# A change to a kernel

A Trainium2 kernel in raw Bass. Each change is traced through the code before it is run; then its result is given, and at the end why.

## The inputs

From the reference program:

~~~python
kernel_name = 'mk_xattn_ffn_d4_seqx_r8_6f2d93'
~~~

The reference program's inputs, by name, type and shape:

~~~text
x: float32 [1, 1024, 128]
ctx_1024: float32 [1, 6404, 128]
mask_BxSxS2_bf1: bool [1, 1024, 6404]
L0_xattn_Wq: float32 [128, 128]
L0_xattn_bq: float32 [128]
L0_xattn_Wk: float32 [128, 128]
L0_xattn_bk: float32 [128]
L0_xattn_Wv: float32 [128, 128]
L0_xattn_bv: float32 [128]
L0_xattn_Wo: float32 [128, 128]
L0_xattn_bo: float32 [128]
L0_ffn_w_gate: float32 [128, 8]
L0_ffn_c_fc: float32 [8, 128, 384]
L0_ffn_c_proj: float32 [8, 192, 128]
L1_xattn_W_q: float32 [128, 128]
L1_xattn_b_q: float32 [128]
L1_xattn_W_k: float32 [128, 128]
L1_xattn_b_k: float32 [128]
L1_xattn_W_v: float32 [128, 128]
L1_xattn_b_v: float32 [128]
L1_xattn_W_out: float32 [128, 128]
L1_xattn_b_out: float32 [128]
L1_ffn_norm_w: float32 [128]
L1_ffn_router_w: float32 [128, 8]
L1_ffn_w1: float32 [8, 128, 256]
L1_ffn_w3: float32 [8, 128, 256]
L1_ffn_w2: float32 [8, 256, 128]
L2_xattn_Wq: float32 [128, 128]
L2_xattn_Wk: float32 [128, 128]
L2_xattn_Wv: float32 [128, 128]
L2_xattn_Wo: float32 [128, 128]
L2_ffn_router_w: float32 [128, 8]
L2_ffn_router_b: float32 [8]
L2_ffn_expert_up: float32 [8, 512, 128]
L2_ffn_expert_down: float32 [8, 128, 512]
L3_xattn_W_q: float32 [128, 128]
L3_xattn_b_q: float32 [128]
L3_xattn_W_k: float32 [128, 128]
L3_xattn_b_k: float32 [128]
L3_xattn_W_v: float32 [128, 128]
L3_xattn_b_v: float32 [128]
L3_xattn_W_o: float32 [128, 128]
L3_xattn_b_o: float32 [128]
L3_ffn_Wr: float32 [8, 128]
L3_ffn_br: float32 [8]
L3_ffn_Wl1: float32 [8, 128, 512]
L3_ffn_bl1: float32 [8, 512]
L3_ffn_Wl2: float32 [8, 256, 128]
L3_ffn_bl2: float32 [8, 128]
L3_ffn_biases_N: float32 [8]
~~~

## The kernel

This version passes the check below. Parts that the changes do not touch are left out, as marked.

~~~python
from contextlib import ExitStack
import concourse.bass as bass
from concourse import mybir
ALU = mybir.AluOpType
ACT = mybir.ActivationFunctionType
AX = mybir.AxisListType
F32 = mybir.dt.float32
F16 = mybir.dt.float16
U32 = mybir.dt.uint32
U16 = mybir.dt.uint16
U8 = mybir.dt.uint8
I32 = mybir.dt.int32
P = 128
D = 128
T = 1024
NT = T // P
KEYS = 6404
HEADS, DH = 16, 8
HG = 4
NG = HEADS // HG
ROWS = P // HG
QB = 512
NQB = T // QB
QT = QB // P
KT = -(-KEYS // P)
CH = 512
NCH = -(-KEYS // CH)
VC = DH + 1
M_ROW = 3 * DH
# ... lines 30 to 39 stand in the diff
FFN = [dict(fs=96, nk=2, gated=True, act=ACT.Silu, loops=1, alpha=1.0, beta=0.0),
       dict(fs=128, nk=2, gated=True, act=ACT.Silu, loops=2, alpha=1e-9, beta=1.0),
       dict(fs=128, nk=4, gated=False, act=ACT.Gelu, loops=1, alpha=1.0, beta=0.0),
       dict(fs=128, nk=2, gated=True, act=ACT.Silu, loops=1, alpha=0.0, beta=1.0)]
def keys_of(kt):
    return min(P, KEYS - kt * P)
def chunk_of(c):
    return min(CH, KEYS - c * CH)
class Count:
    def __init__(self, handle):
        self.handle, self.n = handle, 0
    def by(self, instruction, step=1):
        instruction.then_inc(self.handle, step)
        self.n += step
        return self.n
def build(nc, A, out):
    ctx = ExitStack()
    with ctx:
        def sb(name, shape, dt=F32):
            return ctx.enter_context(nc.sbuf_tensor(name, shape, dt))
        pe, act, dve, pool, sp = nc.tensor, nc.scalar, nc.vector, nc.gpsimd, nc.sync
        S = ctx.enter_context(nc.psum_tensor("scores", [P, 4, CH], F32))
        MX = ctx.enter_context(nc.psum_tensor("side", [P, SIDE, CH], F32))
        AV = ctx.enter_context(nc.psum_tensor("av", [P, CH], F32))
        MISC = MX[:, 2, :]
        ctxT = sb("ctxT", [P, KEYS])
        xs = sb("xs", [P, NT, D])
        xn = sb("xn", [P, NT, D])
        xnT = sb("xnT", [P, T])
        sq = sb("sq", [P, NT, D])
        stat = sb("stat", [P, 4, NT])
        KA = sb("KA", [P, KEYS], F16)
        KB = sb("KB", [P, KEYS], F16)
        V_all = sb("V_all", [P, KT, HEADS, VC])
        Vst = sb("Vst", [P, KT, HG, VC])
        Qst = sb("Qst", [P, NG, T], F16)
        QPa = sb("QPa", [P, HG, QB], F16)
        QPb = sb("QPb", [P, HG, QB], F16)
        prob = sb("prob", [P, RING, 2 * QB])
        kb32 = sb("kb32", [P, 2, CH])
        hi16 = sb("hi16", [P, 2, CH], F16)
        mpart = sb("mpart", [P, QT, HG, NCH])
        mm = sb("mm", [P, QT, HG])
        Mx = sb("Mx", [P, QT, HG, ROWS])
# ... lines 84 to 100 stand in the diff
        Wg = sb("Wg", [P, E])
        rbias = sb("rbias", [P, 2, E])
        normw = sb("normw", [P, D])
        b1 = sb("b1", [P, E, 4])
        msum = sb("msum", [P, PIECES])
        mflag = sb("mflag", [P, 2])
        mcount = sb("mcount", [P, 1], I32)
# ... lines 108 to 114 stand in the diff
        yacc = sq
        cwT = kb32[0:E].rearrange("p a c -> p (a c)")
        m8 = sq[:].rearrange("p t d -> p (t d)").bitcast(U8).rearrange("p (a r c) -> p a r c", a=4, r=2)
        m16 = xn[:].rearrange("p t d -> p (t d)").bitcast(F16).rearrange("p (a r c) -> p a r c", a=2, r=2)
        zs = o_tok
        lg = sb("lg", [P, NT, E])
        sel = sb("sel", [P, NT, E])
        top = sb("top", [P, NT, E])
        idx = sb("idx", [P, NT, E], U32)
        idf = sb("idf", [P, NT, E])
        msk = sb("msk", [P, NT, E])
        t1 = sb("t1", [P, NT, E])
# ... lines 127 to 143 stand in the diff
        mask_n, mask_read = [0, 0], {}
        side = {"n": 0, "bank": 0, "read": {}}
        def side_bank():
            side["bank"] = b = side["n"] % SIDE
            side["n"] += 1
            wait(pe, *side["read"].get(b, ("seq", 0)))
            return MX[:, b, :]
        def side_read(name):
            side["read"][side["bank"]] = (name, sem[name].n)
        def barrier():
            nc.all_engine_barrier(sems_to_clear=cleared)
            for c in sem.values():
                c.n = 0
            mask_n[:] = [0, 0]
            mask_read.clear()
            side.update(n=0, read={})
        def wait(eng, name, value=None):
            value = sem[name].n if value is None else value
            if value > 0:
                eng.wait_ge(sem[name].handle, value)
        def after(eng):
            wait(eng, "seq")
            return eng
        def step(instruction):
            sem["seq"].by(instruction)
# ... lines 169 to 175 stand in the diff
            f = FFN[l]
            nin = f["fs"] * f["nk"] * (2 if f["gated"] else 1)
            d_ffn[l].by(sp.dma_start(Fin[:, :, 0:nin], A[f"Fin{l}"]), 16)
            d_ffn[l].by(sp.dma_start(Fout[0:f["fs"], :, 0:f["nk"], :], A[f"Fout{l}"]), 16)
            d_ffn[l].by(sp.dma_start(Wg[:], A[f"Wg{l}"]), 16)
            if l == 1:
                d_ffn[l].by(sp.dma_start(normw[:], A["normw"].partition_broadcast(P)), 16)
            if l >= 2:
                d_ffn[l].by(sp.dma_start(rbias[:], A[f"rb{l}"].partition_broadcast(P)), 16)
            if l == 3:
                d_ffn[l].by(sp.dma_start(b1[:], A["b1"]), 16)
                d_ffn[l].by(sp.dma_start(b2[:], A["b2"]), 16)
        def loaded(eng, c):
            eng.wait_ge(c.handle, c.n)
        for dst, src in ((xs, A["x"].rearrange("(t p) d -> p t d", p=P)), (cst, A["cst"]),
                         (ident, A["ident"]), (upper, A["upper"]), (ones, A["ones"])):
# ... lines 192 to 200 stand in the diff
        pool.memset(Vst[:], 0.0)
        dve.memset(oS[:], 0.0)
        barrier()
        def broadcast(ap, shape):
            return ap.broadcast_to(shape)
        def norm(dst, src, eps, centre=True, weight=None):
            full = [P, NT, D]
            cur = src
            if centre:
# ... lines 210 to 212 left out
                cur = dst
# ... lines 214 to 217 left out
            step(after(dve).reciprocal(stat[:, 3, :], stat[:, 2, :]))
            step(after(dve).tensor_tensor(dst[:], cur[:], broadcast(stat[:, 3, :].unsqueeze(2), full), ALU.mult))
            if weight is not None:
                step(after(dve).tensor_tensor(dst[:], dst[:], broadcast(weight[:].unsqueeze(1), full), ALU.mult))
        def transpose_tiles(dst, tile_of):
            for b in range(NQB):
                after(pe)
                for t in range(QT):
                    last = pe.transpose(S[:, b, t * P:(t + 1) * P], tile_of(b * QT + t), ident[:])
# ... lines 227 to 242 stand in the diff
            slot = i % 2
            load, conv = f"mload{2 * kind + slot}", f"mconv{kind}"
            wait(sp, conv, i - 1)
            sem[load].by(sp.dma_start(m8[0:n, kind, slot, 0:w], src), 16)
            wait(pool, load)
            wait(pool, *mask_read.get((kind, slot), ("seq", 0)))
            sem[conv].by(pool.tensor_scalar(m16[0:n, kind, slot, 0:w], m8[0:n, kind, slot, 0:w], 1.0, MASKED,
                                            ALU.subtract, ALU.mult))
            wait(pe, conv)
            return m16[0:n, kind, slot, 0:w]
        def read_by(kind, name):
            mask_read[kind, (mask_n[kind] - 1) % 2] = (name, sem[name].n)
        ITEMS = [(qt, c, h) for qt in range(QT) for c in range(NCH) for h in range(HG)]
        def max_product(i, K, QPn, qb, masked, tile):
# ... lines 257 to 261 left out
            bank = side_bank()[:, 0:w]
            ins = pe.matmul(bank, QPn[:, h, qt * P:(qt + 1) * P], K[:, c * CH:c * CH + w],
                            start=True, stop=not masked)
            if masked:
                ins = pe.matmul(bank, bigI[:], tile[0], start=False, stop=True)
            sem["mxs"].by(ins)
            if masked:
                read_by(1, "mxs")
            wait(dve, "mxs")
            sem["mxr"].by(dve.tensor_reduce(mpart[:, qt, h, c:c + 1], bank, AX.X, ALU.max))
            side_read("mxr")
        def phase(l, probs, ready_q, K, QP, nxt, kprep, pending, store_o, ring, qb, masked):
            softmax = l != 2
            items = []
            if nxt is not None and softmax:
                items = ITEMS
            mtile = [None]
            done = 0
            group_done = {}
# ... lines 281 to 296 stand in the diff
                if masked and half == 0:
                    mask16["tile"] = mask_tile(0, A["maskT"][kt * P:kt * P + n, qb * QB:(qb + 1) * QB], n, QB)
                r = ring["n"]
                ring["n"] += 1
                wait(pe, "exp", r - 1)
                if kt == 0 and half == 0:
                    wait(pe, "qready", ready_q)
                for i in range(2):
                    bank = S[0:n, 2 * (r % 2) + i, :]
                    ins = pe.matmul(bank, K[:, kt * P:kt * P + n], QP[:, 2 * half + i, :], start=True, stop=not masked)
                    if masked:
                        ins = pe.matmul(bank, bigI[0:n, 0:n], mask16["tile"], start=False, stop=True)
                sem["score"].by(ins)
                if masked:
                    read_by(0, "score")
                wait(act, "score")
                wait(act, "av", ring["owner"][r % RING])
                sem["exp"].by(act.activation(
                    probs[0:n, r % RING, :], S[0:n, 2 * (r % 2):2 * (r % 2) + 2, :].rearrange("p a b -> p (a b)"),
                    ACT.Exp if softmax else ACT.Sigmoid, scale=SCALE))
                group_done[2 * kt + half] = (sem["exp"].n, r)
            def attend(kt):
                n = keys_of(kt)
                wait(pe, "exp", group_done[2 * kt + 1][0])
                if kt == 0:
                    wait(pe, "avout")
                    wait(pe, "vstage")
                for h in range(HG):
                    slot = group_done[2 * kt + h // 2][1] % RING
                    ins = pe.matmul(AV[ROWS * h:ROWS * h + VC, :], Vst[0:n, kt, h, :],
                                    probs[0:n, slot, (h % 2) * QB:(h % 2) * QB + QB],
                                    start=kt == 0, stop=kt == KT - 1)
                sem["av"].by(ins)
                for half in range(2):
                    ring["owner"][group_done[2 * kt + half][1] % RING] = sem["av"].n
# ... lines 332 to 336 left out
            for kt in range(KT + LAG):
                if kt < KT:
                    scores(kt, 0)
                    maxima(4 * kt + 2)
                    scores(kt, 1)
                    maxima(4 * kt + 3)
                    if kt == LAG - 1:
                        for p in pending:
                            p()
                        pending.clear()
                if kt >= LAG:
                    attend(kt - LAG)
# ... lines 349 to 355 stand in the diff
                wait(act, "av", av_end)
                wait(act, "otr")
                sem["avout"].by(act.activation(oS[:], AV[:], ACT.Copy))
                wait(pe, "avout")
                bank = side_bank()
                for qt in range(QT):
                    ins = pe.transpose(bank[:, qt * P:(qt + 1) * P], oS[:, qt * P:(qt + 1) * P], ident[:])
                sem["otr"].by(ins)
                wait(dve, "otr")
                o = bank.rearrange("p (q h c) -> p q h c", q=QT, h=HG)
                dst = store_o()
                if softmax:
                    wait(dve, "ostore")
                    if masked:
                        sem["dvs"].by(dve.tensor_scalar(rden[:], o[:, :, :, DH], 1e-30, None, ALU.max))
                        wait(dve, "dvs")
                        sem["dvs"].by(dve.reciprocal(rden[:], rden[:]))
                    else:
                        sem["dvs"].by(dve.reciprocal(rden[:], o[:, :, :, DH]))
                    wait(dve, "dvs")
                    sem["ostore"].by(dve.tensor_tensor(dst, o[:, :, :, 0:DH],
                                                         broadcast(rden[:].unsqueeze(3), [P, QT, HG, DH]), ALU.mult))
                else:
                    sem["ostore"].by(dve.tensor_copy(dst, o[:, :, :, 0:DH]))
                side_read("ostore")
            av_end = sem["av"].n
            pending.append(output)
        def finish_max(QPn, masked):
            wait(dve, "mxr")
            sem["dvs"].by(dve.tensor_reduce(mm[:], mpart[:], AX.X, ALU.max))
            wait(dve, "dvs")
            wait(dve, "mtr")
            if masked:
                sem["dvs"].by(dve.tensor_scalar(mm[:], mm[:], M_LEAST * M_SCALE, None, ALU.max))
                wait(dve, "dvs")
            sem["dvs"].by(dve.tensor_scalar(Mx[:, :, :, M_ROW], mm[:], -1.0 / M_SCALE, None, ALU.mult))
            wait(pe, "dvs")
            bank = side_bank()
            for qt in range(QT):
                ins = pe.transpose(bank[:, qt * P:(qt + 1) * P], Mx[:, qt, :, :].rearrange("p h r -> p (h r)"), ident[:])
            sem["mtr"].by(ins)
            wait(dve, "mtr")
            wait(dve, "mxs")
            for h in range(HG):
                rows = slice(ROWS * h, ROWS * h + ROWS)
                sem["qready"].by(dve.tensor_tensor(QPn[rows, h, :], QPn[rows, h, :], bank[rows, :], ALU.add))
            side_read("qready")
        def fill(QPn, g, qb):
            flat = Qst[:].rearrange("p g t -> p (g t)")
            for h in range(HG):
                rows = slice(ROWS * h, ROWS * h + ROWS)
                sem["qready"].by(dve.tensor_copy(QPn[rows, h, :], flat[rows, bass.ds(g * T + qb * QB, QB)]))
        def stage_v(g):
            src = V_all[:].rearrange("p k h c -> p k (h c)")
            dst = Vst[:].rearrange("p k h c -> p k (h c)")
            w = HG * VC
            full = KT - 1
# ... lines 413 to 458 stand in the diff
            with nc.Fori(0, NG - 1) as g:
                group(l, g, False, masked)
# ... lines 461 to 476 stand in the diff
            sem["dvs"].by(dve.tensor_scalar(mflag[:, 1:2], mflag[:, 0:1], 257.0 * n, None, ALU.is_ge))
            wait(pe, "dvs")
            bank = side_bank()
            sem["msum"].by(pe.matmul(bank[:, 0:1], ones[:], mflag[:, 1:2], start=True, stop=True))
            wait(dve, "msum")
            sem["ostore"].by(dve.tensor_copy(mcount[:], bank[:, 0:1]))
            side_read("ostore")
        def masked_groups():
# ... lines 485 to 497 stand in the diff
                n = keys_of(kt)
                last = pe.matmul(MISC[:, 0:HEADS * VC], ones[0:n, :], V_all[0:n, kt, :, :].rearrange("p h c -> p (h c)"),
                                 start=kt == 0, stop=kt == KT - 1)
            step(last)
            mean = MISC[:, 0:HEADS * VC].rearrange("p (h c) -> p h c", h=HEADS)[:, :, 0:DH]
            step(after(dve).tensor_scalar(vmean[:].rearrange("p (h c) -> p h c", h=HEADS), mean, 1.0 / KEYS, None, ALU.mult))
            step(after(dve).tensor_scalar(rowany[:], rowany[:], -1.0, 1.0, ALU.mult, ALU.add))
            for t in range(NT):
                step(after(dve).scalar_tensor_tensor(o_tok[:, t, :], vmean[:], rowany[:, t:t + 1], o_tok[:, t, :],
                                                     ALU.mult, ALU.add))
            barrier()
        def attention(l):
# ... lines 510 to 566 stand in the diff
                with nc.If(n == P):
                    groups(l, False)
                with nc.Else():
# ... lines 570 to 575 stand in the diff
                for t in range(QT):
                    tt = b * QT + t
                    last = pe.matmul(MX[:, b, t * P:(t + 1) * P], xnT[:, tt * P:(tt + 1) * P], w["o"][:],
                                     start=True, stop=True)
                step(last)
            for b in range(NQB):
                src = MX[:, b, :].rearrange("p (t d) -> p t d", d=D)
                part = xs[:, b * QT:(b + 1) * QT, :]
                step(after(dve).tensor_tensor(part, part, src, ALU.add))
            step(after(dve).tensor_tensor(xs[:], xs[:], broadcast(w["r"][:, 1, :].unsqueeze(1), [P, NT, D]), ALU.add))
            barrier()
        def route(l):
            f = FFN[l]
            full = [P, NT, E]
            L = MISC[:, 0:NT * E].rearrange("p (t e) -> p t e", e=E)
            after(pe)
            for t in range(NT):
                last = pe.matmul(L[:, t, :], xnT[:, t * P:(t + 1) * P], Wg[:], start=True, stop=True)
# ... lines 594 to 603 left out
            for t in range(NT):
                last = dve.max(top[:, t, :], by[:, t, :])
            step(last)
            after(dve)
            for t in range(NT):
                last = dve.max_index(idx[:, t, :], top[:, t, :], by[:, t, :])
# ... lines 610 to 622 left out
            step(after(dve).scalar_tensor_tensor(r1[:, 0, :], r1[:, 2, :], f["beta"], r1[:, 1, :], ALU.mult, ALU.add))
            step(after(dve).reciprocal(r1[:, 1, :], r1[:, 0, :]))
            if l == 0:
                step(after(dve).memset(cum[:, 0, :], 0.0))
                for t in range(NT - 1):
                    step(after(dve).tensor_tensor(cum[:, t + 1, :], cum[:, t, :], msk[:, t, :], ALU.add))
                flat = [a[:].rearrange("p t e -> p (t e)") for a in (msk, cum)]
                after(pe)
                pe.matmul(MISC[:, 0:NT * E], upper[:], flat[0], start=True, stop=False)
                step(pe.matmul(MISC[:, 0:NT * E], ones[:], flat[1], start=False, stop=True))
# ... lines 633 to 651 stand in the diff
            def finish(unit, k, b, hbuf):
                bank = MX[:, unit % 2, :]
                wait(pe, "hready")
                wait(pe, "yread", QT * (unit - 1))
# ... lines 656 to 662 stand in the diff
                for t in range(QT):
                    tt = b * QT + t
                    wait(dve, "yread", sem["yread"].n - QT)
# ... lines 666 to 672 stand in the diff
                    for j in range(nk):
                        sides = ([j, nk + j] if gated else [j])
# ... lines 675 to 681 stand in the diff
                        wait(act, "y", unit - 1)
                        bias = b1Cur[:, k, j:j + 1] if l == 3 else 0.0
                        if gated:
                            wait(act, "hready", n_act - 1)
                            sem["hact"].by(act.activation(gA[0:fs, q, :], S[0:fs, 2 * q, :], f["act"], bias=bias))
                            wait(dve, "hact")
                            if l == 3:
                                ins = dve.scalar_tensor_tensor(hT[0:fs, hb, j, :], S[0:fs, 2 * q + 1, :],
                                                               b1Cur[:, k, nk + j:nk + j + 1], gA[0:fs, q, :],
                                                               ALU.add, ALU.mult)
                            else:
                                ins = dve.tensor_tensor(hT[0:fs, hb, j, :], S[0:fs, 2 * q + 1, :], gA[0:fs, q, :],
                                                        ALU.mult)
                        else:
                            ins = act.activation(hT[0:fs, hb, j, :], S[0:fs, 2 * q, :], f["act"])
                        sem["hready"].by(ins)
                        n_act += 1
                    if todo:
                        todo.pop(0)()
                    ready = sem["hready"].n
                    def later(unit=unit, k=k, b=b, hb=hb):
# ... lines 703 to 713 stand in the diff
            norm(xn, xs, 1e-5)
            if l == 1:
                state = zs
                step(after(dve).tensor_copy(zs[:], xn[:]))
            for loop in range(f["loops"]):
                if l == 1:
                    norm(xn, zs, 1e-6, centre=False, weight=normw)
                transpose_tiles(xnT, lambda t: xn[:, t, :])
                route(l)
                if l == 3:
                    for b in range(NQB):
                        after(pe)
                        for t in range(QT):
                            last = pe.transpose(S[0:E, b, t * P:(t + 1) * P], cw[:, b * QT + t, :], ident[:])
                        step(last)
                        step(after(dve).tensor_copy(cwT[:, b * CH:(b + 1) * CH], S[0:E, b, :]))
                    for b in range(NQB):
                        after(pe)
                        for t in range(QT):
                            tt = b * QT + t
                            last = pe.matmul(S[:, b, t * P:(t + 1) * P], cwT[:, tt * P:(tt + 1) * P], b2[:],
                                             start=True, stop=True)
                        step(last)
                        step(after(dve).tensor_copy(yacc[:, b * QT:(b + 1) * QT, :],
                                                    S[:, b, :].rearrange("p (t d) -> p t d", d=D)))
# ... lines 739 to 746 stand in the diff
        zeros = sb("zeros", [P, P])
        pool.memset(zeros[:], 0.0)
        for eng in (pe, act, dve, pool):
            loaded(eng, d_const)
        barrier()
        for l in range(4):
            load_ffn(l)
            if l < 3:
# ... lines 755 to 757 left out
            barrier()
        d_out.by(sp.dma_start(out.rearrange("(t p) d -> p t d", p=P), xs[:]), 16)
        loaded(sp, d_out)
def _layout(i):
# ... lines 762 to 765 left out
    a["mask"] = np.asarray(i["mask_BxSxS2_bf1"])[0].view(np.uint8)
    a["maskT"] = a["mask"].T
    a["ctxT"] = np.asarray(i["ctx_1024"])[0].T
    names = [("L0_xattn_", "Wq bq Wk bk Wv bv Wo bo"), ("L1_xattn_", "W_q b_q W_k b_k W_v b_v W_out b_out"),
             ("L2_xattn_", "Wq - Wk - Wv - Wo -"), ("L3_xattn_", "W_q b_q W_k b_k W_v b_v W_o b_o")]
    def stack(w):
        s = np.zeros((D, NG, HG, 4, DH), f)
        s[:, :, :, 0:3, :] = w.reshape(D, NG, HG, 1, DH)
# ... lines 774 to 783 stand in the diff
    a["Fout0"] = n["L0_ffn_c_proj"].reshape(E, 2, 96, D).transpose(2, 0, 1, 3)
    a["Wg0"] = n["L0_ffn_w_gate"]
    a["Fin1"] = np.concatenate([n["L1_ffn_w1"], n["L1_ffn_w3"]], axis=2).transpose(1, 0, 2)
    a["Fout1"] = n["L1_ffn_w2"].reshape(E, 2, P, D).transpose(2, 0, 1, 3)
    a["Wg1"] = n["L1_ffn_router_w"]
    a["normw"] = n["L1_ffn_norm_w"]
    a["Fin2"] = n["L2_ffn_expert_up"].transpose(2, 0, 1)
    a["Fout2"] = n["L2_ffn_expert_down"].transpose(0, 2, 1).reshape(E, 4, P, D).transpose(2, 0, 1, 3)
    a["Wg2"] = n["L2_ffn_router_w"]
    a["rb2"] = np.stack([n["L2_ffn_router_b"], np.zeros(E, f)])
    a["Fin3"] = n["L3_ffn_Wl1"].transpose(1, 0, 2)
    a["Fout3"] = n["L3_ffn_Wl2"].reshape(E, 2, P, D).transpose(2, 0, 1, 3)
    a["Wg3"] = n["L3_ffn_Wr"].T
    a["rb3"] = np.stack([n["L3_ffn_br"], n["L3_ffn_biases_N"]])
# ... lines 798 to 805 stand in the diff
    a["iota"] = np.arange(E, dtype=f)
    return {k: np.ascontiguousarray(v) for k, v in a.items()}
def kernel(**inputs):
    import concourse.bacc as _bacc
    from concourse import mybir as _mybir
    from concourse.bass_utils import run_bass_kernel_spmd as _run
    nc = _bacc.Bacc("TRN2", target_bir_lowering=False, num_devices=1)
    arrays, args = {}, {}
# ... lines 814 to 820 left out
~~~

## The check

Each version is built for the chip and then run in the instruction-level simulator with its race detector on. The run must end, and the outputs must be finite and agree with the reference within bounds. A version can fail by a data race, a semaphore race, a deadlock, NaN or inf, wrong values, a read of memory that it has not written, or a refusal by the build. The simulator fills memory that was never written with NaN and refuses most reads of bytes that still belong to an earlier tile. The race detector takes semaphore waits and drains, with what follows from them, as order. Queue order serves between TensorE's matmuls and transposes, except in the row-tile case below; on another engine it does not order a compute instruction's write after an earlier compute instruction's read, whatever the distance. It also counts as data races, when nothing orders them, two engines on one PSUM bank and 32-partition quadrant, reads included; two matmuls from different row tiles of one tiling mode into one bank and quadrant; and two Pool instructions in which different Q7 cores both read or both write the same 16 partitions, the cores being counted from each operand's start partition. A wait on an engine's compute instruction covers its earlier compute instructions. Most reads of SBUF or PSUM bytes last written under another tensor's name are refused, padding included.

## Change 1, to the kernel above

~~~diff
--- before.py
+++ after.py
@@ -30,10 +30,12 @@
 M_SCALE = 64.0
 SCALE = float(DH) ** -0.5
 E = 8
+EU = 4
 CAPACITY = 512
 MASKED = 32768.0
 M_LEAST = -16384.0
-PIECES = 4
+PIECES = 8
+CTX_PIECES = [(0, 2), (2, 6), (6, 10), (10, NCH)]
 RING = 4
 SIDE = 3
 LAG = 1
@@ -84,17 +86,17 @@
         oS = sb("oS", [P, QB])
         rden = sb("rden", [P, QT, HG])
         o_tok = sb("o_tok", [P, NT, D])
-        cst = sb("cst", [P, 5])
+        cst = sb("cst", [P, 3])
         ident = sb("ident", [P, P])
         upper = sb("upper", [P, P])
         ones = sb("ones", [P, P])
         iota = sb("iota", [P, E])
-        aw = [dict(q=sb(f"Wq{i}", [P, NG, P]), k=sb(f"Wk{i}", [P, NG, P]), v=sb(f"Wv{i}", [P, P]),
-                   o=sb(f"Wo{i}", [P, P]), b=sb(f"bqk{i}", [P, 2, NG]), r=sb(f"bvo{i}", [P, 2, P]))
+        aw = [dict(q=sb(f"Wq{i}", [P, NG, P]), k=sb(f"Wk{i}", [P, P]), v=sb(f"Wv{i}", [P, P]),
+                   o=sb(f"Wo{i}", [P, P]), b=sb(f"bq{i}", [P, NG]), bk=sb(f"bk{i}", [P, 1]), r=sb(f"bvo{i}", [P, 2, P]))
               for i in range(2)]
-        WkCur = sb("WkCur", [P, P])
-        bCur = sb("bCur", [P, 2])
-        bq = sb("bq", [P, 2, 2, NG])
+        bq = sb("bq", [P, 2, NG])
+        lo16 = sb("lo16", [P, 2, CH], F16)
+        kparts = nc.dram_tensor("kparts", [2, 2, P, KEYS], F16, kind="Internal").ap()
         Fin = sb("Fin", [P, E, 512])
         Fout = sb("Fout", [P, E, 4, D])
         FinCur = sb("FinCur", [P, 2, 512])
@@ -108,7 +110,7 @@
         rowany = sb("rowany", [P, NT])
         vmean = sb("vmean", [P, D])
         bigI = sb("bigI", [P, P], F16)
-        b1Cur = sb("b1Cur", [P, 2, 4])
+        b1Cur = sb("b1Cur", [P, EU, 4])
         b2 = sb("b2", [E, D])
         hT = prob[:].rearrange("p r (k c) -> p (r k) c", c=CH).rearrange("p (a b) c -> p a b c", a=2)
         gA = kb32
@@ -127,17 +129,18 @@
         t2 = sb("t2", [P, NT, E])
         cum = sb("cum", [P, NT, E])
         cw = sb("cw", [P, NT, E])
-        cwCur = sb("cwCur", [P, NT, 2])
+        cwCur = sb("cwCur", [P, NT, EU])
         r1 = sb("r1", [P, 3, NT])
-        names = ["seq", "score", "exp", "av", "mxs", "mxr", "kproj", "ksplit", "kstack", "qready", "ostore",
-                 "vstage", "wcur", "avout", "otr", "dvs", "mtr", "proj", "evac", "stack", "h", "hact", "hready",
-                 "y", "yread", "cur", "mload0", "mload1", "mload2", "mload3", "mconv0", "mconv1", "msum"]
+        names = ["seq", "score", "exp", "av", "mxs", "mxr", "qproj", "qsplit", "qstack", "kproj", "kcopy", "ksplit", "kput0", "kput1", "kget", "qready", "ostore",
+                 "vstage", "avout", "otr", "dvs", "mtr", "proj", "evac", "stack", "h", "hact", "hready",
+                 "y", "yread", "cur", "cwcur", "mload0", "mload1", "mload2", "mload3", "mconv0", "mconv1", "msum"]
         handles = [ctx.enter_context(nc.semaphore("s_" + n)) for n in names]
         sem = {n: Count(h) for n, h in zip(names, handles)}
         cleared = range(min(h.num for h in handles), max(h.num for h in handles) + 1)
         assert len(cleared) == len(handles)
         d_const = Count(ctx.enter_context(nc.semaphore("d_const")))
-        d_ctx = Count(ctx.enter_context(nc.semaphore("d_ctx")))
+        d_ctx = [Count(ctx.enter_context(nc.semaphore(f"d_ctx{i}"))) for i in range(len(CTX_PIECES))]
+        d_stack = [Count(ctx.enter_context(nc.semaphore(f"d_stack{i}"))) for i in range(4)]
         d_attn = [Count(ctx.enter_context(nc.semaphore(f"d_attn{i}"))) for i in range(4)]
         d_ffn = [Count(ctx.enter_context(nc.semaphore(f"d_ffn{i}"))) for i in range(4)]
         d_out = Count(ctx.enter_context(nc.semaphore("d_out")))
@@ -169,7 +172,7 @@
         def load_attn(l):
             w = aw[l % 2]
             for dst, src in ((w["q"], A[f"Wq{l}"]), (w["k"], A[f"Wk{l}"]), (w["v"], A[f"Wv{l}"]),
-                             (w["o"], A[f"Wo{l}"]), (w["b"], A[f"bqk{l}"])):
+                             (w["o"], A[f"Wo{l}"]), (w["b"], A[f"bq{l}"]), (w["bk"], A[f"bk{l}"])):
                 d_attn[l].by(sp.dma_start(dst[:], src), 16)
             d_attn[l].by(sp.dma_start(w["r"][:], A[f"bvo{l}"].partition_broadcast(P)), 16)
         def load_ffn(l):
@@ -192,9 +195,13 @@
             d_const.by(sp.dma_start(dst[:], src), 16)
         d_const.by(sp.dma_start(iota[:], A["iota"].partition_broadcast(P)), 16)
         load_attn(0)
-        d_ctx.by(sp.dma_start(ctxT[:], A["ctxT"]), 16)
-        gam, bet, gamQ, betQ, rowc = (cst[:, i:i + 1] for i in range(5))
+        for d, (a, b) in zip(d_ctx, CTX_PIECES):
+            part = slice(a * CH, min(b * CH, KEYS))
+            d.by(sp.dma_start(ctxT[:, part], A["ctxT"][:, part]), 16)
+        gamma, beta, rowc = (cst[:, i:i + 1] for i in range(3))
         for buf in (QPa, QPb):
+            pool.memset(buf[:], 0.0)
+        for buf in (KA, KB):
             pool.memset(buf[:], 0.0)
         pool.memset(Mx[:], 0.0)
         pool.memset(V_all[:, :, :, DH:VC], 1.0)
@@ -227,16 +234,46 @@
                 step(last)
             step(after(act).activation(dst[:, 0:CH], S[:, 0, :], ACT.Copy))
             step(after(dve).tensor_copy(dst[:, CH:T], S[:, 1, :]))
-        def split_chunk(i, dst, w, lhsT, rhs, bias_b, bias_g, gamma, beta, psum, combine, free, ready):
-            free(pe)
-            sem["kproj"].by(pe.matmul(psum[:, 0:w], lhsT, rhs, start=True, stop=True))
+        def stack_q(l, i):
+            g, qb = i // NQB, i % NQB
+            cols = slice(qb * QB, (qb + 1) * QB)
+            psum = S[:, i % 4, :]
+            wait(pe, "qsplit", i - 3)
+            sem["qproj"].by(pe.matmul(psum, aw[l % 2]["q"][:, g, :], xnT[:, cols], start=True, stop=True))
+            wait(act, "qproj")
+            wait(act, "qstack", i - 1)
+            act.activation(hi16[:, i % 2, :], psum, ACT.Identity, bias=bq[:, 1, g:g + 1], scale=gamma)
+            sem["qsplit"].by(act.activation(kb32[:, i % 2, :], psum, ACT.Identity, bias=bq[:, 0, g:g + 1], scale=beta))
+            wait(dve, "qsplit")
+            sem["qstack"].by(dve.tensor_tensor(Qst[:, g, cols], kb32[:, i % 2, :], hi16[:, i % 2, :], ALU.add))
+        def project_k(l, c, sub):
+            w = chunk_of(c)
+            cols = slice(c * CH, c * CH + w)
+            slot, used = c % 2, 32 * (c // 2)
+            bias = aw[l % 2]["bk"][:]
+            bank = side_bank()[:, 0:w]
+            sem["kproj"].by(pe.matmul(bank, aw[l % 2]["k"][:], ctxT[:, cols], start=True, stop=True))
             wait(act, "kproj")
-            wait(act, "kstack", ready[0] + i - 1)
-            act.activation(hi16[:, i % 2, 0:w], psum[:, 0:w], ACT.Identity, bias=bias_g, scale=gamma)
-            ins = act.activation(kb32[:, i % 2, 0:w], psum[:, 0:w], ACT.Identity, bias=bias_b, scale=beta)
-            sem["ksplit"].by(ins)
-            wait(combine, "ksplit")
-            sem["kstack"].by(combine.tensor_tensor(dst, kb32[:, i % 2, 0:w], hi16[:, i % 2, 0:w], ALU.add))
+            wait(act, f"kput{slot}", used)
+            wait(act, "ksplit", c - 1)
+            act.activation(hi16[:, slot, 0:w], bank, ACT.Identity, bias=bias)
+            sem["kcopy"].by(act.activation(kb32[:, slot, 0:w], bank, ACT.Identity, bias=bias))
+            side_read("kcopy")
+            wait(sub, "kcopy")
+            wait(sub, f"kput{slot}", used)
+            sem["ksplit"].by(sub.tensor_tensor(lo16[:, slot, 0:w], kb32[:, slot, 0:w], hi16[:, slot, 0:w], ALU.subtract))
+            wait(sp, "kcopy")
+            wait(sp, "ksplit")
+            for part, buf in enumerate((hi16, lo16)):
+                sem[f"kput{slot}"].by(sp.dma_start(kparts[l % 2, part, :, cols], buf[:, slot, 0:w]), 16)
+        def put_k():
+            wait(sp, "kput0")
+            wait(sp, "kput1")
+        def get_stack(dst, l, g, count):
+            for h in range(HG):
+                for block, part in enumerate((0, 0, 1)):
+                    row = ROWS * h + DH * block
+                    count.by(sp.dma_start(dst[row:row + DH, :], kparts[l % 2, part, bass.ds(g * HG * DH + h * DH, DH), :]), 16)
         def mask_tile(kind, src, n, w):
             i = mask_n[kind]
             mask_n[kind] += 1
@@ -281,16 +318,8 @@
             def max_item(i):
                 if i == 0:
                     wait(pe, "qready", nxt[3])
-                    wait(pe, "kstack", nxt[2])
+                    wait(pe, "kget", nxt[2])
                 max_product(i, nxt[0], nxt[1], 1 - qb, masked, mtile)
-            def prep_item(c):
-                w = chunk_of(c)
-                def free(eng):
-                    if c == 0:
-                        wait(eng, "wcur")
-                split_chunk(c, KB[:, c * CH:c * CH + w], w, WkCur[:], ctxT[:, c * CH:c * CH + w],
-                            bCur[:, 0:1], bCur[:, 1:2], gam, bet, side_bank(), pool, free, (0,))
-                side_read("ksplit")
             mask16 = {}
             def scores(kt, half):
                 n = keys_of(kt)
@@ -349,7 +378,7 @@
                 if kt < KT:
                     maxima(4 * kt + 4)
                 if kprep and kt >= 3 and (kt - 3) % 3 == 0 and (kt - 3) // 3 < NCH:
-                    prep_item((kt - 3) // 3)
+                    project_k(l + 1, (kt - 3) // 3, pool)
                 if kt == KT - 1 and items:
                     finish_max(nxt[1], masked)
             def output():
@@ -413,46 +442,59 @@
             pool.tensor_copy(dst[:, 0:full, :], src[:, 0:full, bass.ds(g * w, w)])
             n = keys_of(full)
             sem["vstage"].by(pool.tensor_copy(dst[0:n, full, :], src[0:n, full, bass.ds(g * w, w)]))
-        def stage_w(l, g):
-            flat = aw[l % 2]["k"][:].rearrange("p g c -> p (g c)")
-            sem["wcur"].by(pool.tensor_copy(WkCur[:], flat[:, bass.ds(g * P, P)]))
-            for j in range(2):
-                sem["wcur"].by(pool.tensor_copy(bCur[:, j:j + 1], bq[:, 1, j, bass.ds(g, 1)]))
         def group(l, g, last, masked=False):
-            softmax = l != 2
             ring = {"n": 0, "owner": [0] * RING}
             pending = []
             stage_v(g)
             if not last:
-                stage_w(l, g + 1)
+                get_stack(KB, l, g + 1, sem["kget"])
             fill(QPb, g, 1)
             q1 = sem["qready"].n
             def store(qb):
                 def at():
                     return o_tok[:, qb * QT:(qb + 1) * QT, bass.ds(g * ROWS, ROWS)].rearrange("p q (h c) -> p q h c", h=HG)
                 return at
-            phase(l, prob, 0, KA, QPa, (KA, QPb, 0, q1), not last, pending, store(0), ring, 0, masked)
+            phase(l, prob, 0, KA, QPa, (KA, QPb, 0, q1), last and l < 3, pending, store(0), ring, 0, masked)
             ready = sem["qready"].n
             nxt = None
             if not last:
                 wait(dve, "score")
                 fill(QPa, g + 1, 0)
-                nxt = (KB, QPa, NCH, sem["qready"].n)
+                nxt = (KB, QPa, sem["kget"].n, sem["qready"].n)
             phase(l, prob, ready, KA, QPb, nxt, False, pending, store(1), ring, 1, masked)
             for p in pending:
                 p()
             if not last:
                 wait(dve, "score")
-                wait(dve, "kstack")
+                wait(dve, "kget")
                 step(dve.tensor_copy(KA[:], KB[:]))
+            elif l < 3:
+                put_k()
             barrier()
-        def first_max(masked):
+        VJ = -(-KT // 4)
+        def project_v(l, j):
+            bank = side_bank()
+            tiles = range(4 * j, min(4 * j + 4, KT))
+            for kt in tiles:
+                n = keys_of(kt)
+                ins = pe.matmul(bank[0:n, (kt % 4) * P:(kt % 4 + 1) * P], ctxT[:, kt * P:kt * P + n],
+                                aw[l % 2]["v"][:], start=True, stop=True)
+            sem["proj"].by(ins)
+            wait(act, "proj")
+            for part in ([t for t in tiles if keys_of(t) == P], [t for t in tiles if keys_of(t) < P]):
+                if part:
+                    a, k, n = part[0], len(part), keys_of(part[0])
+                    src = bank[0:n, (a % 4) * P:(a % 4 + k) * P].rearrange("p (k h c) -> p k h c", k=k, h=HEADS)
+                    sem["evac"].by(act.activation(V_all[0:n, a:a + k, :, 0:DH], src, ACT.Copy))
+            side_read("evac")
+        def first_max(l, masked):
             tile = [None]
+            every = len(ITEMS) // VJ
             for i in range(len(ITEMS)):
                 if i == 0:
                     wait(pe, "qready")
-                    wait(pe, "kstack")
-                    wait(pe, "evac")
+                if not masked and i % every == 0 and i // every < VJ:
+                    project_v(l, i // every)
                 max_product(i, KA, QPa, 0, masked, tile)
             finish_max(QPa, masked)
         def groups(l, masked):
@@ -461,16 +503,15 @@
             group(l, NG - 1, True, masked)
         def sum_mask():
             n = KEYS * T // P // 2 // PIECES
-            assert n == KEYS and 257 * n < 1 << 24
+            assert n * 2 * PIECES * P == KEYS * T and 257 * n < 1 << 24
             flat = A["mask"].rearrange("(p r) k -> p (r k)", p=P)
+            both = prob[:].rearrange("p (a r) c -> p a (r c)", a=2).bitcast(U16)
             for i in range(PIECES):
-                buf = KB[:] if i % 2 else prob[:].rearrange("p r c -> p (r c)").bitcast(F16)[:, 0:n]
+                buf = both[:, i % 2, 0:n]
                 wait(sp, "msum", i - 1)
-                load = sem[f"mload{i % 2}"]
-                load.by(sp.dma_start(buf.bitcast(U8), flat[:, 2 * i * n:2 * (i + 1) * n]), 16)
+                sem[f"mload{i % 2}"].by(sp.dma_start(buf.bitcast(U8), flat[:, 2 * i * n:2 * (i + 1) * n]), 16)
                 wait(act, f"mload{i % 2}")
-                sem["msum"].by(act.activation(buf.bitcast(U16), buf.bitcast(U16), ACT.Copy,
-                                              accum_out=msum[:, i:i + 1]))
+                sem["msum"].by(act.activation(buf, buf, ACT.Copy, accum_out=msum[:, i:i + 1]))
             wait(dve, "msum")
             sem["dvs"].by(dve.tensor_reduce(mflag[:, 0:1], msum[:], AX.X, ALU.min))
             wait(dve, "dvs")
@@ -485,13 +526,13 @@
             step(after(dve).tensor_scalar(bigI[:], ident[:], MASKED, None, ALU.mult))
             fill(QPa, 0, 0)
             for t in range(NT):
-                u8 = KB[:].bitcast(U8)[:, 0:KEYS]
+                u8 = prob[:].rearrange("p r c -> p (r c)").bitcast(U8)[:, 0:KEYS]
                 wait(sp, "msum", t)
                 sem["mload0"].by(sp.dma_start(u8, A["mask"][t * P:(t + 1) * P, :]), 16)
                 wait(dve, "mload0")
                 sem["msum"].by(dve.tensor_reduce(rowany[:, t:t + 1], u8, AX.X, ALU.max))
             barrier()
-            first_max(True)
+            first_max(0, True)
             barrier()
             groups(0, True)
             for kt in range(KT):
@@ -510,57 +551,39 @@
             w = aw[l % 2]
             norm(xn, xs, 1e-5)
             transpose_tiles(xnT, lambda t: xn[:, t, :])
-            loaded(dve, d_attn[l])
-            for side, const, factors in ((0, 0.0, (betQ, gamQ)), (1, rowc, (bet, gam))):
-                for j, factor in enumerate(factors):
-                    step(after(dve).tensor_scalar(bq[:, side, j, :], w["b"][:, side, :], const, factor, ALU.add, ALU.mult))
             for eng in (pe, act, dve, pool):
                 loaded(eng, d_attn[l])
-                loaded(eng, d_ctx)
-            barrier()
-            def run(i, dst, n, lhsT, rhs, side, g):
-                def free(eng):
-                    wait(eng, "ksplit", i - 3)
-                split_chunk(i, dst, n, lhsT, rhs, bq[:, side, 0, g:g + 1], bq[:, side, 1, g:g + 1],
-                            gam if side else gamQ, bet if side else betQ, S[:, i % 4, :], dve, free, (0,))
-            i = 0
-            for g in range(NG):
-                for qb in range(NQB):
-                    run(i, Qst[:, g, qb * QB:(qb + 1) * QB], QB, w["q"][:, g, :], xnT[:, qb * QB:(qb + 1) * QB], 0, g)
-                    i += 1
-            for c in range(NCH):
-                n = chunk_of(c)
-                run(i, KA[:, c * CH:c * CH + n], n, w["k"][:, 0, :], ctxT[:, c * CH:c * CH + n], 1, 0)
-                i += 1
-            for j in range(-(-KT // 4)):
-                tiles = range(4 * j, min(4 * j + 4, KT))
-                wait(pe, "evac", j - 1)
-                for kt in tiles:
-                    n = keys_of(kt)
-                    ins = pe.matmul(MX[0:n, j % 2, (kt % 4) * P:(kt % 4) * P + P], ctxT[:, kt * P:kt * P + n],
-                                    w["v"][:], start=True, stop=True)
-                sem["proj"].by(ins)
-                wait(dve, "proj")
-                parts = [(P, [t for t in tiles if keys_of(t) == P]), (keys_of(KT - 1), [t for t in tiles if keys_of(t) < P])]
-                for n, ts in parts:
-                    if not ts:
-                        continue
-                    k = len(ts)
-                    a = ts[0]
-                    src = MX[0:n, j % 2, (a % 4) * P:(a % 4 + k) * P].rearrange("p (k h c) -> p k h c", k=k, h=HEADS)
-                    for q in range(k):
-                        last = dve.tensor_tensor(V_all[0:n, a + q, :, 0:DH], src[:, q, :, :],
-                                                 w["r"][0:n, 0, :].rearrange("p (h c) -> p h c", h=HEADS), ALU.add)
-                sem["evac"].by(last)
+            for j, factor in enumerate((beta, gamma)):
+                step(after(dve).tensor_scalar(bq[:, j, :], w["b"][:], factor, None, ALU.mult))
+            wait(act, "seq")
+            wait(pe, "seq")
+            for i in range(NG * NQB):
+                stack_q(l, i)
+            if l == 0:
+                for buf in (KA, KB):
+                    step(after(dve).tensor_scalar(buf[:], buf[:], rowc, None, ALU.add))
+                wait(act, "qstack")
+                for d, (a, b) in zip(d_ctx, CTX_PIECES):
+                    loaded(pe, d)
+                    for c in range(a, b):
+                        project_k(0, c, dve)
+                put_k()
+                wait(sp, "seq")
+                get_stack(KA, 0, 0, d_stack[0])
+            for eng in (pe, dve):
+                loaded(eng, d_stack[l])
             for t in range(QT):
                 last = pe.matmul(AV[:, t * P:(t + 1) * P], zeros[:], zeros[:], start=True, stop=True)
             sem["proj"].by(last)
-            wait(dve, "kstack")
+            wait(dve, "qstack")
             fill(QPa, 0, 0)
             if l == 0:
                 sum_mask()
             if l != 2:
-                first_max(False)
+                first_max(l, False)
+            else:
+                for j in range(VJ):
+                    project_v(l, j)
             barrier()
             if l == 0:
                 n = nc.values_load(mcount[0:1, 0:1], min_val=0, max_val=P)
@@ -570,6 +593,8 @@
                     masked_groups()
             else:
                 groups(l, False)
+            if l != 2:
+                step(after(dve).tensor_tensor(o_tok[:], o_tok[:], broadcast(w["r"][:, 0, :].unsqueeze(1), [P, NT, D]), ALU.add))
             transpose_tiles(xnT, lambda t: o_tok[:, t, :])
             for b in range(NQB):
                 after(pe)
@@ -633,19 +658,24 @@
                 step(after(dve).tensor_scalar(t2[:], L, float(CAPACITY), None, ALU.is_lt))
                 step(after(dve).tensor_tensor(t1[:], t1[:], t2[:], ALU.mult))
             step(after(dve).tensor_tensor(cw[:], t1[:], broadcast(r1[:, 1, :].unsqueeze(2), full), ALU.mult))
-        def experts(l, pair):
+        def experts(l, four):
             f = FFN[l]
             fs, nk, gated = f["fs"], f["nk"], f["gated"]
             nin = fs * nk * (2 if gated else 1)
             flat = Fin[:].rearrange("p e c -> p (e c)")
-            for k in range(2):
-                sem["cur"].by(dve.tensor_copy(FinCur[:, k, 0:nin], flat[:, bass.ds(pair * 1024 + k * 512, nin)]))
-            sem["cur"].by(dve.tensor_copy(cwCur[:], cw[:, :, bass.ds(pair * 2, 2)]))
+            w_read = {}
+            def stage(k):
+                wait(pool, "h", w_read.get(k - 2, 0))
+                sem["cur"].by(pool.tensor_copy(FinCur[:, k % 2, 0:nin], flat[:, bass.ds((four * EU + k) * 512, nin)]))
+                return sem["cur"].n
+            sem["cwcur"].by(dve.tensor_copy(cwCur[:], cw[:, :, bass.ds(four * EU, EU)]))
             if l == 3:
                 b1f = b1[:].rearrange("p e c -> p (e c)")
-                sem["cur"].by(dve.tensor_copy(b1Cur[:].rearrange("p a b -> p (a b)"), b1f[:, bass.ds(pair * 8, 8)]))
-            wait(pe, "cur")
-            wait(act, "cur")
+                sem["cwcur"].by(dve.tensor_copy(b1Cur[:].rearrange("p a b -> p (a b)"),
+                                                b1f[:, bass.ds(four * EU * 4, EU * 4)]))
+            wait(act, "cwcur")
+            wait(dve, "cwcur")
+            staged = {0: stage(0), 1: stage(1)}
             outf = Fout[:].rearrange("p e k d -> p (e k d)")
             todo = []
             n_act = 0
@@ -656,7 +686,7 @@
                 for t in range(QT):
                     for j in range(nk):
                         ins = pe.matmul(bank[:, t * P:(t + 1) * P], hT[0:fs, hbuf, j, t * P:(t + 1) * P],
-                                        outf[0:fs, bass.ds(pair * 2 * 4 * D + (k * 4 + j) * D, D)],
+                                        outf[0:fs, bass.ds(four * EU * 4 * D + (k * 4 + j) * D, D)],
                                         start=j == 0, stop=j == nk - 1)
                 sem["y"].by(ins)
                 wait(dve, "y")
@@ -666,7 +696,8 @@
                     sem["yread"].by(dve.scalar_tensor_tensor(yacc[:, tt, :], bank[:, t * P:(t + 1) * P],
                                                              cwCur[:, tt, k:k + 1], yacc[:, tt, :], ALU.mult, ALU.add))
             unit = 0
-            for k in range(2):
+            for k in range(EU):
+                wait(pe, "cur", staged[k])
                 for b in range(NQB):
                     hb = unit % 2
                     tok = slice(b * CH, (b + 1) * CH)
@@ -675,7 +706,7 @@
                         q = n_act % 2
                         wait(pe, "hready", n_act - 1)
                         for s, col in enumerate(sides):
-                            ins = pe.matmul(S[0:fs, 2 * q + s, :], FinCur[:, k, col * fs:(col + 1) * fs], xnT[:, tok],
+                            ins = pe.matmul(S[0:fs, 2 * q + s, :], FinCur[:, k % 2, col * fs:(col + 1) * fs], xnT[:, tok],
                                             start=True, stop=True)
                         sem["h"].by(ins)
                         wait(act, "h")
@@ -703,11 +734,16 @@
                         finish(unit, k, b, hb)
                     todo.append(later)
                     unit += 1
+                w_read[k] = sem["h"].n
+                if k + 2 < EU:
+                    staged[k + 2] = stage(k + 2)
             for x in todo:
                 x()
             barrier()
         def ffn(l):
             f = FFN[l]
+            if l < 3:
+                get_stack(KA, l + 1, 0, d_stack[l + 1])
             for eng in (pe, dve, act, pool):
                 loaded(eng, d_ffn[l])
             state = xs
@@ -739,8 +775,8 @@
                 else:
                     step(after(dve).memset(yacc[:], 0.0))
                 barrier()
-                with nc.Fori(0, E // 2) as pair:
-                    experts(l, pair)
+                with nc.Fori(0, E // EU) as four:
+                    experts(l, four)
                 step(after(dve).tensor_tensor(state[:], state[:], yacc[:], ALU.add))
             if l == 1:
                 step(after(dve).tensor_tensor(xs[:], xs[:], zs[:], ALU.add))
@@ -774,10 +810,10 @@
         return s.reshape(D, NG, P)
     for l, (pre, ns) in enumerate(names):
         wq, bq, wk, bk, wv, bv, wo, bo = (np.zeros(D, f) if n == "-" else np.asarray(i[pre + n]) for n in ns.split())
-        a[f"Wq{l}"], a[f"Wk{l}"] = stack(wq.T), stack(wk.T)
+        a[f"Wq{l}"], a[f"Wk{l}"] = stack(wq.T), wk.T
         a[f"Wv{l}"], a[f"Wo{l}"] = wv.T, wo.T
-        b = np.stack([stack(np.broadcast_to(x, (D, D)))[0] for x in (bq, bk)])
-        a[f"bqk{l}"] = b.transpose(2, 0, 1)
+        a[f"bq{l}"] = stack(np.broadcast_to(bq, (D, D)))[0].T
+        a[f"bk{l}"] = bk.reshape(D, 1)
         a[f"bvo{l}"] = np.stack([bv, bo])
     n = {k: np.asarray(v) for k, v in i.items() if "ffn" in k}
     a["Fin0"] = n["L0_ffn_c_fc"].transpose(1, 0, 2)
@@ -798,8 +834,8 @@
     a["b1"] = n["L3_ffn_bl1"].reshape(E, 4, P).transpose(2, 0, 1)
     a["b2"] = n["L3_ffn_bl2"]
     r = np.arange(P) % ROWS
-    lo_k, lo_q = (r >= 2 * DH) & (r < 3 * DH), (r >= DH) & (r < 2 * DH)
-    a["cst"] = np.stack([np.where(lo_k, -1, 1), lo_k, np.where(lo_q, -1, 1), lo_q, M_SCALE * (r == M_ROW)], 1).astype(f)
+    lo_q = (r >= DH) & (r < 2 * DH)
+    a["cst"] = np.stack([np.where(lo_q, -1, 1), lo_q, M_SCALE * (r == M_ROW)], 1).astype(f)
     a["ident"] = np.eye(P, dtype=f)
     a["upper"] = np.triu(np.ones((P, P), f), 1)
     a["ones"] = np.ones((P, P), f)
~~~

### Trace

1. Hunks in order.
- Constants: EU=4, PIECES=8, CTX_PIECES covers chunks 0..12.
- SBUF: cst has three columns, Wk is [P,P], new bk, bq [P,2,NG], lo16 and DRAM kparts; WkCur and bCur go.
- b1Cur and cwCur widen to EU.
- Semaphores: qproj/qsplit/qstack, kcopy, kput0/1, kget, cwcur, four d_ctx, four d_stack.
- load_attn also loads bk. ctxT arrives in pieces. KA and KB are zeroed.
- split_chunk becomes stack_q, project_k, put_k and get_stack.
- phase: prep_item becomes `project_k(l + 1, ..., pool)`. group fetches KB by DMA.
- V projection moves into first_max through side banks, and its bias moves to o_tok.
- sum_mask works in halves of prob. The masked path reads prob.
- experts handles four per trip, staged by Pool. ffn fetches the next KA.
- Host layout follows.

2. Is stack_q ordered? Trip i=0 writes S bank 0, and i=4 waits for qsplit 1, so bank 0 has been read. ACT at i=2 waits for qstack 1, which frees slot 0 of hi16 and kb32. At i=7 it waits for 6. bq is written under seq, and `wait(act, "seq")` covers it. Values: in rows 8..15 of each 32, gamma=-1 and beta=1, so the sum is psum minus hi; elsewhere it is hi. Holds.

3. Layer 0 project_k: c=0 takes side bank 0, c=2 has used=32 and waits for both DMAs of c=0 on kput0, and c=12 waits for 192. `wait(act, "ksplit", c - 1)` keeps kb32 safe. lo16 is protected by the sub engine's kput wait. Each kput reaches its full multiple before the slot's next DMAs are issued, because those follow the rewrite, so increments of two chunks do not mix. ACT's wait on qstack keeps the last Q slot safe.

4. get_stack: rows 32h+0..7 and 8..15 take hi, 16..23 take lo. Row 24 is M_ROW and holds 64 from the rowc add, made on zeroed KA and KB before `wait(sp, "seq")`. KB is fetched at rows 0..23 only and copied whole to KA, so row 24 survives. The DRAM source is complete after put_k. One group's fetch is 12 DMAs, 192 counts, and PE and DVE wait for the full count.

5. V: VJ=13, ITEMS=208, every=16, so project_v runs at i=0,16,...,192. The last has tiles 48..50, with tile 50 holding 4 keys. It reads only written rows, and the first group follows a barrier. Without the bias in V, softmax rows sum to one, and the bias is added to o_tok after the groups. Fully masked rows take vmean without the bias and get it in that same add. Layer 2 has no bias.

6. sum_mask: n=3202, the assertion gives 3202*2*8*128 = 6404*1024, and a half of prob has 4096 u16. Piece 2 waits for msum 1 before reusing half 0. The threshold 257*3202 matches one piece. The masked path needs 6404 bytes of prob's 16384.

7. experts: stage(0) and stage(1) fill both slots. After k=0, w_read[0] is the h count and stage(2) waits for it on Pool, then PE waits for staged[2]. cwCur and b1Cur are waited for by ACT and DVE. The outf offset is four*2048 elements, matching four experts of 4*D. Two trips cover eight experts. Closed.

8. Now the moved read: who covers layer l+1's weights? In group, `last and l < 3` is passed as kprep, so phase at kt=3 of layer 0's last group issues `project_k(l + 1, ...)` with l=0. That issues `pe.matmul(bank, aw[l % 2]["k"][:], ...)` on Wk1, and ACT with bias `aw[l % 2]["bk"][:]` from bk1. Both are written by load_attn(1), whose DMAs increment d_attn[1]. The printed waits on that family are `loaded(eng, d_attn[l])` at the top of attention(l), here d_attn[0]. d_attn[1] is awaited only in attention(1), after these reads.

9. Could something else order them? The call of load_attn(l+1) falls in the left-out lines 755-757 under `if l < 3:`; its exact place is unseen. If it precedes attention(l), the load is in flight; if it came later, the read would find Wk1 unwritten. The before version's phase used only the current layer's weights, through `WkCur` and `bCur`, so it never needed the earlier wait. PE waits before the read are side-bank reads, exp, qready and vstage; none follows from d_attn[1]. ACT waits for kproj and kput, also not from it.

10. Does a barrier serve? It resets only the `cleared` handles, and d_attn lies outside them. An engine's rendezvous shows that SP issued the loads. The Trainium skill, on DMA, gives the completion semaphore as the author's ordering and says that sharing a queue does not order a dependent DMA. Later kput or kget counts on SP are other DMAs' semaphores. It does describe strongly ordered increments per SDMA engine, but the check takes order from semaphore waits and drains, and no wait names this load. The barrier's own drain is not printed as a wait for DMA completion; the code itself uses `loaded` for the weights at the top of `attention(l)`.

11. Same gap at layers 1 and 2 for aw[0] and aw[1]. ctxT is safe: PE waited for every piece at layer 0. KA's fetch in ffn(l) follows put_k and a barrier, and d_stack[l+1] is awaited by PE and DVE.

12. Weighing: stacks, slots, mask sum and expert staging all close. What remains is PE's read of Wk1 and ACT's read of bk1 against the loading DMAs, unordered on every path through the last group. In time the load has probably landed long before, so values would likely be right; the detector would report the pair. The expected first failure is a data race.

Verdict before the run: it fails with a data race (chance of passing: 14 in 100).

### Result

The version failed with a data race.

~~~text
RaceCondition: Single-core race (core 0)
READ(Wk0) without proper synchronization with prior op WRITE(Wk0) that updates d_attn2 to 32, but this READ only waited on d_attn2 >= 0. The prior op is SDMA packets on HWDGE queue of SP (qSPDynamicHW) engines 0,1,2,3,4,5,6,7,8,9,10,11,12,13,14,15 (#152 on engine 0).
Prior Instruction I-20050 :  SP DMACopy out=[dt.float32@Wk0_set:[[128, 128], [1, 128]]] in=[dt.float32@in_Wk2_set:[[128, 128], [1, 128]]] queue=qSPDynamicHW mode=Copy oob_is_err=True cce_op=AluOpType.bypass single_packet=False ant_dge_precooked=True  update:S[d_attn2]+=16
Current Instruction I-24894 :  PE Matmult wait:S[s_mxr]>=15 out=[dt.float32@side_set+1024:[[1536, 128], [1, 512]]] in=[dt.float32@ctxT_set:[[6404, 128], [1, 512]], dt.float32@Wk0_set:[[128, 128], [1, 128]]] start_tensor_calc=True stop_tensor_calc=True tile_size=(128, 128) tile_position=(0, 0)  update:S[s_kproj]++1
~~~

## Trying a fix

Step 8 found it, and step 11 its layer-1 case: the message's PE Matmult reads `Wk0`, filled by layer 2's load, having waited on `d_attn2` for 0, while the named write raises it to 32. ACT's `bk` read needs the same order, and so does layer 2.

~~~diff
--- before.py
+++ after.py
@@ -455,4 +455,7 @@
                     return o_tok[:, qb * QT:(qb + 1) * QT, bass.ds(g * ROWS, ROWS)].rearrange("p q (h c) -> p q h c", h=HG)
                 return at
+            if last and l < 3:
+                for eng in (pe, act):
+                    loaded(eng, d_attn[l + 1])
             phase(l, prob, 0, KA, QPa, (KA, QPb, 0, q1), last and l < 3, pending, store(0), ring, 0, masked)
             ready = sem["qready"].n
~~~

PE and ACT, the only engines that read the next layer's weights early, now wait for all seven loads, 112 counts, in the last group of layers 0 to 2. The message shows the load issued before the read, so the count should be complete and reachable. `d_attn` is outside the cleared range, so barriers keep it. The remaining risk is a fault hidden later, in layer 1's last group, the expert staging or the layer-2 path; recounting the slots and counts there found none. Chance of passing: 84 in 100.

The patched version passed the check.

The run confirms that the patched version passes, with the message's race gone; it was not run on a chip. The patch cures the fault. PE and ACT now wait for all seven loads before the last group's first phase, so scores and maxima that need none of them can no longer overlap a late load. That layer 0 needs the wait is not shown: no run tested the wait there alone. The message shows a load issued before the read for layer 2's load only; that `d_attn[l + 1].n` is already complete where the patch waits in layers 0 and 2 rests on left-out lines.

## Why change 1 failed

The deciding rule is the Trainium skill's on DMA: a reader knows that data has landed once it has waited for the full completion increment, or for something that is ordered after every write of that DMA. Before the change `prep_item` read `WkCur`, copied from the current layer's weights, which `loaded(eng, d_attn[l])` had already covered at the top of `attention(l)`.

On a chip nothing would guarantee the order, but how early the load is issued lies in unprinted lines, so actual harm is unclear and not run.

The trace in hindsight. The verdict was right, and step 8 decided it; step 11 holds the reported case. Step 9 lists PE's waits without the earlier `loaded(eng, d_stack[l])`, so its "none follows from d_attn[1]" is not shown for layer 0; nor is its "also not from it" for ACT, whose `kproj` wait follows PE's waits. Step 10 sets the increments of later DMAs aside because "no wait names this load", which is not enough: the check also takes what follows from a wait as order. Step 12 overreaches with "unordered on every path through the last group" and centres on "PE's read of Wk1", while the layer-0 pair, which is earlier in the program, is not the one reported.

A likely reason, which the message does not confirm: if load_attn(1) was issued before attention(0), the layer-0 `kput` DMAs of 128 partitions follow it on SP's queue, and `put_k()` waits for them before the `d_stack[0]` DMAs that PE awaits. By the Trainium skill's page on DMA, a semaphore increment lands only after every earlier write from its SDMA engine. In layer 1 the `d_stack[1]` DMAs are issued in ffn(0). The `kget` DMAs of its earlier groups do follow the load if that was issued before attention(1), but each has 8 rows, which by the same page takes 8 of the 16 engines, so they cannot vouch for the rest.

The place of the load in step 9 rested on left-out lines; the message shows it as the prior operation of the read. ACT's read of `bk` is unnamed by the message, but the patched version covers it too. The failing run does not settle steps 2 to 7 by itself; the patched version keeps those lines and passes.

To carry over. When a change makes one layer read the next layer's weights early, check that each reading engine, here PE for the matrix and ACT for the bias, waits before the moved read for that next load's full completion count, or for something that is ordered after all of that load's writes.
